# A change to a kernel

A Trainium2 kernel in raw Bass. Each change is traced through the code before it is run; then its result is given, and at the end why.

## The inputs

The reference program's inputs, by name, type and shape:

~~~text
x: float32 [8, 1024, 640]
ctx_2048: float32 [8, 64, 1024]
fside_Bx4x4_0: float32 [8, 4, 4]
L0_xattn_w_q: float32 [640, 640]
L0_xattn_w_k: float32 [1024, 640]
L0_xattn_w_v: float32 [1024, 640]
L0_xattn_w_k_ip: float32 [1024, 640]
L0_xattn_w_v_ip: float32 [1024, 640]
L0_xattn_w_out: float32 [640, 640]
L0_xattn_b_out: float32 [640]
~~~

## The kernel

This version passes the check below. Parts that the changes do not touch are left out, as marked.

~~~python
from contextlib import ExitStack
import concourse.bass as bass
from concourse import mybir
F32 = mybir.dt.float32
F32R = mybir.dt.float32r
ACT = mybir.ActivationFunctionType
ALU = mybir.AluOpType
AX = mybir.AxisListType
P = 128
HEADS, DH = 20, 32
NIP = 8
BOXES = 4
NEG = -10000.0
GRID = 32
GQ = 512
GT = GQ // P
LINE = 64
RING = 4
LOADS = 7
WRING = 5
Q_AHEAD = 2
def attention_kernel(nc, xT_dram, textT, ipT, bbox, w_q, w_k, w_v, w_k_ip, w_v_ip, w_out, b_out, grid_x, grid_y, outT):
    B, D, S = xT_dram.shape
    C, TT = textT.shape
    TI = ipT.shape[1]
    NTEXT = TT // B
    KEYS = NTEXT + NIP
    KD, KC = D // P, C // P
    GPB = S // GQ
    NG = B * GPB
    TPB = S // P
    HPT = P // DH
    PAIRS = HEADS // 2
    HP = P // 2
    CW = HPT * KEYS
# ... lines 36 to 40 left out
    x_half = xT_dram.rearrange("b (k p) (h q) -> h b p k q", p=P, q=GQ)
    out_half = outT.rearrange("b (m p) (h q) -> h b m p q", p=P, q=GQ)
    k_scratch = nc.dram_tensor("k_scratch", (P, B, KD * KEYS), F32).ap()
    v_scratch = nc.dram_tensor("v_scratch", (TT, D), F32).ap()
    v_ip_scratch = nc.dram_tensor("v_ip_scratch", (TI, D), F32).ap()
    whole = ExitStack()
    with whole:
        def sb(name, shape, dt=F32, stack=whole):
            return stack.enter_context(nc.sbuf_tensor(name, shape, dt))
        def sem(name):
            return whole.enter_context(nc.semaphore(name))
        bank = [whole.enter_context(nc.psum_tensor(f"bank{i}", [P, 512], F32)) for i in range(8)]
        ident = sb("ident", [P, P])
        wq_hi, wq_lo = sb("wq_hi", [P, KD, D], F32R), sb("wq_lo", [P, KD, D], F32R)
        wo_hi, wo_lo = sb("wo_hi", [P, KD, D], F32R), sb("wo_lo", [P, KD, D], F32R)
        xin = sb("xin", [P, 2, KD, GQ])
        xT_hi, xT_lo = sb("xT_hi", [P, KD * GQ], F32R), sb("xT_lo", [P, KD * GQ], F32R)
        qT_hi, qT_lo = sb("qT_hi", [P, KD, GQ], F32R), sb("qT_lo", [P, KD, GQ], F32R)
        k_hi, k_lo = sb("k_hi", [P, KD, HPT, KEYS], F32R), sb("k_lo", [P, KD, HPT, KEYS], F32R)
        k_raw = sb("k_raw", [P, KD, KEYS])
        mask = sb("mask", [P, B * TPB, NIP])
        bias = sb("bias", [P, LINE])
        v_raw = sb("v_raw", [P, D])
# ... lines 64 to 69 left out
        q_ready, q_hi_done, q_lo_done = sem("q_ready"), sem("q_hi_done"), sem("q_lo_done")
        k_zeroed, k_raw_loaded, k_hi_built, k_built = (sem(n) for n in ("k_zeroed", "k_raw_loaded", "k_hi_built", "k_built"))
        l_bank = bank[6:8]
# ... lines 73 to 75 left out
        def three(dst, a_hi, a_lo, b_hi, b_lo, first, last):
            nc.tensor.matmul(dst, a_hi, b_hi, start=first, stop=False)
            nc.tensor.matmul(dst, a_hi, b_lo, start=False, stop=False)
            return nc.tensor.matmul(dst, a_lo, b_hi, start=False, stop=last)
        def x_tile(t, k):
            return t[:, k * GQ:(k + 1) * GQ]
# ... lines 82 to 86 left out
        def q_steps(pe, g, m, k0=0, k1=KD):
            cols = slice(m * P, (m + 1) * P)
            for k in range(k0, k1):
                if m == 0:
                    pe.wait_ge(xT_lo_done, KD * g + k + 1)
                ins = three(l_bank[(m + 1) % 2][:], wq_hi[:, k, cols], wq_lo[:, k, cols], x_tile(xT_hi, k), x_tile(xT_lo, k), k == 0, k == KD - 1)
            if k1 == KD:
                ins.then_inc(q_ready, 1)
        def q_hi_part(act, g, m):
            act.wait_ge(q_ready, KD * g + m + 1)
            nc.scalar.activation(qT_hi[:, m, :], l_bank[(m + 1) % 2][:], ACT.Copy).then_inc(q_hi_done, 1)
        def q_lo_part(dve, g, m):
            dve.wait_ge(q_hi_done, KD * g + m + 1)
            nc.vector.tensor_tensor(qT_lo[:, m, :], l_bank[(m + 1) % 2][:], qT_hi[:, m, :].bitcast(F32), ALU.subtract).then_inc(q_lo_done, 1)
        def k_head(t, j):
            return t[j * DH:(j + 1) * DH, :, j, :]
        def k_hi_part(act, b, raw=None):
            if raw is None:
# ... lines 105 to 108 left out
        def k_lo_part(dve, b, raw=None):
            raw = k_raw[:] if raw is None else raw
# ... lines 111 to 113 left out
        def load_k(sp, b):
            sp.dma_start(k_raw[:].rearrange("p m k -> p (m k)"), k_scratch[:, b, :]).then_inc(k_raw_loaded, 16)
        s_bank, t_bank, v_bank = bank[0:4], bank[2:4], bank[4:6]
        v_raw_loaded, v_zeroed, v_lo_zeroed, v_hi_built, v_built = (
            sem(n) for n in ("v_raw_loaded", "v_zeroed", "v_lo_zeroed", "v_hi_built", "v_built"))
        score_ready, pT_ready, pv_ready, out_ready = (sem(n) for n in ("score_ready", "pT_ready", "pv_ready", "out_ready"))
        score_copied, exp_done, res_done, pT_hi_done, pv_moved, oT_hi_done = (
            sem(n) for n in ("score_copied", "exp_done", "res_done", "pT_hi_done", "pv_moved", "oT_hi_done"))
        max_done, sum_done, inv_done, pT_lo_done, pv_added, out_done = (
            sem(n) for n in ("max_done", "sum_done", "inv_done", "pT_lo_done", "pv_added", "out_done"))
        mask_added, max_subbed, prob_done, oT_lo_done = (sem(n) for n in ("mask_added", "max_subbed", "prob_done", "oT_lo_done"))
        last_max_subbed, last_prob_done = sem("last_max_subbed"), sem("last_prob_done")
        stored = [sem("stored0"), sem("stored1")]
# ... lines 127 to 131 left out
        def subtract_top(eng, t):
            for n, (k0, k1) in enumerate(SPANS):
                s = tile(t)[:, :, k0:k1]
                ins = eng.tensor_tensor(s, s, top[:, t, n, :].unsqueeze(2).broadcast_to([P, HEADS, k1 - k0]), ALU.subtract)
            return ins
        def scale_by_inv(eng, t):
            for n, (k0, k1) in enumerate(SPANS):
                s = tile(t)[:, :, k0:k1]
                ins = eng.tensor_tensor(s, s, inv[:, t, n, :].unsqueeze(2).broadcast_to([P, HEADS, k1 - k0]), ALU.mult)
            return ins
        def score_unit(pe, g, n, b, new_batch):
            if n < 2:
                wait(pe, score_copied, UNITS * g)
            elif n < 4:
                wait(pe, pT_lo_done, PAIRS * g)
            else:
                pe.wait_ge(score_copied, UNITS * g + n - 3)
            if n == 0 and new_batch:
                pe.wait_ge(k_built, HPT * (b + 1))
            for half in range(2):
                t, m = divmod(2 * n + half, KD)
                if t == 0:
                    pe.wait_ge(q_lo_done, KD * g + m + 1)
                q_cols = slice(t * P, (t + 1) * P)
                keys = [k[:, m, :, :].rearrange("p j k -> p (j k)") for k in (k_hi, k_lo)]
                ins = three(s_bank[n % 4][:, half * CW:(half + 1) * CW], qT_hi[:, m, q_cols], qT_lo[:, m, q_cols], *keys, True, True)
            ins.then_inc(score_ready, 1)
# ... lines 159 to 161 left out
        def exponentials(act, g, t, shared):
            if shared and t == GT - 1:
                act.wait_ge(last_max_subbed, shared)
# ... lines 165 to 167 left out
        def maxima(dve, g, t):
            dve.wait_ge(mask_added, GT * g + t + 1)
            for n, (k0, k1) in enumerate(SPANS):
                ins = nc.vector.tensor_reduce(top[:, t, n, :], tile(t)[:, :, k0:k1], AX.X, ALU.max)
            ins.then_inc(max_done, 1)
        def sums(dve, g, t):
            dve.wait_ge(exp_done, GT * g + t + 1)
            for span, (k0, k1) in enumerate(SPANS):
                nc.vector.tensor_reduce(total[:, t, span, :], tile(t)[:, :, k0:k1], AX.X, ALU.add).then_inc(sum_done, 1)
            dve.wait_ge(sum_done, 2 * (GT * g + t + 1))
            nc.vector.reciprocal(inv[:, t, :, :], total[:, t, :, :]).then_inc(inv_done, 1)
        def add_mask(pool, g, t):
# ... lines 180 to 182 left out
            nc.gpsimd.tensor_tensor(ip, ip, m, ALU.add).then_inc(mask_added, 1)
# ... lines 184 to 190 left out
        with setup:
            tails = sb("tails", [P, KC, 2, TI], F32R, setup)
            ipT_parts = sb("ipT_parts", [P, KC, 2, TI], F32R, setup)
            w_raw = sb("w_raw", [P, LOADS, D], F32, setup)
            k_ip = sb("k_ip", [TI, D], F32, setup)
            boxes = sb("boxes", [P, B * BOXES, 4], F32, setup)
            inside_x = sb("inside_x", [P, 4, B * BOXES], F32, setup)
            inside = sb("inside", [P, B, BOXES, TPB], F32, setup)
# ... lines 199 to 201 left out
            v_text = sb("v_text", [P, BLOCKS, D], F32, setup)
            v_ip, v_ip_lo, v_tail_lo = (sb(n, [TI, D], F32, setup) for n in ("v_ip", "v_ip_lo", "v_tail_lo"))
            gx, gy = grid[:, 0:1], grid[:, 1:1 + TPB]
            ctx_raw = prob[:, 0:RING * (TT + TI)].rearrange("p (r t) -> p r t", r=RING)
            k_all = prob[:, RING * (TT + TI):RING * (TT + TI) + B * KD * KEYS].rearrange("p (b m k) -> p b m k", b=B, m=KD)
            in_y0 = RING * (TT + TI) + B * KD * KEYS
            inside_y = prob[:, in_y0:in_y0 + 2 * B * BOXES * TPB].rearrange("p (e n t) -> p e n t", e=2, t=TPB)
            any_in = inside_y[:, 1, 0:B, :]
# ... lines 210 to 220 left out
            weights = {"v": w_v, "k": w_k, "v_ip": w_v_ip, "k_ip": w_k_ip, "q": w_q, "out": w_out}
            key_chunks = [c for c in chunks if c[0] in ("k", "k_ip")]
            value_chunks = chunks[V0:WO0]
            def split_dst(c):
# ... lines 225 to 227 left out
                if name == "out":
                    return wo_hi[:, k, :], wo_lo[:, k, :]
                return place(name, k)
            def place(name, k):
                if name in ("k", "k_ip"):
# ... lines 233 to 235 left out
                    return wo_hi[:, s - RING, :], wo_lo[:, s - RING, :]
                s = value_chunks.index((name, k)) % WRING
                return wo_hi[:, s, :], wo_lo[:, s, :]
            ctx_loaded = [sem(f"ctx_loaded{i}") for i in range(RING)]
            w_loaded = [sem(f"w_loaded{i}") for i in range(LOADS)]
# ... lines 241 to 252 left out
                c = chunks.index((name, k))
                eng.wait_ge(w_lo_done[c % 2], c // 2 + 1)
            K_IP_BANKS = ((5, 0, 512), (6, 512, D))
            V_IP_BANKS = ((6, 0, 512), (7, 512, D))
            WIDE, NARROW = 416, D - 416
            def v_pieces(i):
                b0 = 3 * (i // 2)
                if i % 2 == 0:
                    return (b0, 0, 0, WIDE), (b0 + 1, 0, WIDE, D)
                return (b0 + 1, NARROW, 0, NARROW), (b0 + 2, 0, NARROW, D)
            with nc.Block() as block:
                @block.sync
                def _(sp):
                    def load_chunk(c):
# ... lines 267 to 273 stand in the diff
                        sp.dma_start(ctx_raw[:, k % RING, 0:TT], textT[k * P:(k + 1) * P, :]).then_inc(ctx_loaded[k % RING], 16)
                        sp.dma_start(ctx_raw[:, k % RING, TT:TT + TI], ipT[k * P:(k + 1) * P, :]).then_inc(ctx_loaded[k % RING], 16)
                    for c in range(V0):
                        name, k = chunks[c]
                        load_chunk(c)
                        if name == ("k" if k < KC - 1 else "k_ip"):
                            load_ctx(k)
                        if (name, k) == ("k_ip", RING - 1):
                            sp.dma_start(bias[:, 0:KD], b_out).then_inc(small_loaded, 16)
                            sp.dma_start(boxes[:].rearrange("p n f -> p (n f)"),
                                         bbox.rearrange("(o b) m f -> o (b m f)", o=1).broadcast_to([P, B * BOXES * 4])).then_inc(small_loaded, 16)
                            sp.dma_start(gx, grid_x).then_inc(small_loaded, 16)
                            sp.dma_start(gy, grid_y).then_inc(small_loaded, 16)
                        if (name, k) == ("k", KC - 1):
                            sp.dma_start(xin[:, 0, :, :], x_half[0, 0]).then_inc(x_loaded[0], 16)
                    for c in range(V0, V0 + WRING):
                        load_chunk(c)
                    sp.dma_start(xin[:, 1, :, :], x_half[1, 0]).then_inc(x_loaded[1], 16)
                    for c in range(V0 + WRING, len(chunks)):
                        load_chunk(c)
                    sp.wait_ge(v_ip_added, 2)
                    sp.wait_ge(v_text_act, 1)
                    sp.wait_ge(v_text_dve, 1)
                    for h in range(2):
                        sp.dma_start(v_raw[h * KEYS:h * KEYS + NTEXT, :], v_text[0:NTEXT, 0, :]).then_inc(v_raw_loaded, 16)
                        sp.dma_start(v_raw[h * KEYS + NTEXT:(h + 1) * KEYS, :], v_ip[0:NIP, :]).then_inc(v_raw_loaded, 16)
                    sp.dma_start(v_ip_scratch, v_ip[:]).then_inc(v_stored, 16)
                    sp.wait_ge(v_text_act, 2)
                    sp.wait_ge(v_text_dve, 6)
                    sp.dma_start(v_scratch[0:(BLOCKS - 1) * P, :].rearrange("(i p) d -> p i d", p=P), v_text[:, 0:BLOCKS - 1, :]).then_inc(v_stored, 16)
                    sp.dma_start(v_scratch[(BLOCKS - 1) * P:TT, :], v_text[0:TAIL, BLOCKS - 1, :]).then_inc(v_stored, 16)
                    sp.wait_ge(v_raw_loaded, 64)
                    sp.wait_ge(v_stored, 48)
                @block.gpsimd
                def _(pool):
                    def lo_chunk(c):
                        hi, lo = split_dst(c)
                        pool.wait_ge(w_hi_done, c + 1)
                        nc.gpsimd.tensor_tensor(lo, w_raw[:, c % LOADS, :], hi.bitcast(F32), ALU.subtract).then_inc(w_lo_done[1], 1)
# ... lines 313 to 319 left out
                    ahead = [c for c in mine if c < V0 + WRING]
                    behind = [c for c in mine if V0 + WRING <= c < WO0]
                    for c in ahead:
# ... lines 323 to 329 left out
                    sub_max(pool, 0, 2, 1)
                    lo_chunk(behind[1])
                    sub_max(pool, 0, 3, 1)
                    lo_chunk(behind[2])
                    normalise(pool, 0, 0, 1)
                    lo_chunk(behind[3])
                    normalise(pool, 0, 1, 1)
                    for c in behind[4:]:
                        lo_chunk(c)
                    normalise(pool, 0, 2, 1)
                    normalise(pool, 0, 3, 1)
                    for c in mine:
                        if c >= WO0:
                            lo_chunk(c)
# ... lines 344 to 350 stand in the diff
                            wait(act, key_w_used, n - RING - WRING + 1)
                        elif name in ("v", "v_ip"):
                            n = value_chunks.index((name, k))
                            if n == 0:
                                act.wait_ge(k_ip_ready, len(K_IP_BANKS))
                                act.wait_ge(k_text_ready, KD)
                            wait(act, value_w_used, n - WRING + 1)
                        elif name == "out":
                            n = max(n for n in range(len(value_chunks)) if n % WRING == k)
                            if value_chunks[n] == ("v", KC - 1):
                                act.wait_ge(v_text_ready, 3 * BLOCKS // 2)
                            elif value_chunks[n] == ("v_ip", KC - 1):
                                act.wait_ge(v_ip_ready, len(V_IP_BANKS))
# ... lines 364 to 369 stand in the diff
                        if name == ("k" if k < KC - 1 else "k_ip"):
                            raw = ctx_raw[:, k % RING, :]
                            act.wait_ge(ctx_loaded[k % RING], 32 * (k // RING + 1))
                            nc.scalar.activation(ctxT_hi[:, k, :], raw[:, 0:TT], ACT.Copy).then_inc(ctx_hi_done, 1)
                            nc.scalar.activation(tails[:, k, 0, :], raw[:, TT - TAIL:TT], ACT.Copy)
                            nc.scalar.activation(ipT_parts[:, k, 0, :], raw[:, TT:TT + TI], ACT.Copy).then_inc(toks_hi_done, 1)
                        if name == "q":
                            if k == 0:
                                act.wait_ge(x_loaded[0], 16)
                            x_hi_part(act, 0, 0, k)
                    for n, (i, c0, c1) in enumerate(K_IP_BANKS):
                        act.wait_ge(k_ip_ready, n + 1)
                        nc.scalar.activation(k_ip_lo[:, c0:c1], bank[i][TI:P, 0:c1 - c0], ACT.Copy).then_inc(k_ip_moved, 1)
                    for m in range(0, KD, 2):
                        act.wait_ge(k_text_ready, m + 1)
                        nc.scalar.activation(k_all[:, :, m, 0:NTEXT], bank[m][:, 0:TT].rearrange("p (b k) -> p b k", b=B),
                                             ACT.Copy, scale=SCALE).then_inc(k_text_act, 1)
                    q_hi_part(act, 0, 0)
                    act.wait_ge(k_ipT_ready, 1)
                    nc.scalar.activation(k_all[:, :, :, NTEXT:KEYS].rearrange("p b m k -> p m b k"),
                                         bank[5][:, 0:KD * TI].rearrange("p (m b k) -> p m b k", b=B, k=NIP), ACT.Copy, scale=SCALE).then_inc(k_ipT_act, 1)
# ... lines 391 to 396 left out
                    for m in range(1, KD):
                        q_hi_part(act, 0, m)
# ... lines 399 to 420 left out
                        round_chunk(c + n)
                    exponentials(act, 0, 3, 0)
                    for c in range(c + 7, WO0 + 4):
                        round_chunk(c)
                    for n, (i, c0, c1) in enumerate(V_IP_BANKS):
                        act.wait_ge(v_ip_ready, n + 1)
                        nc.scalar.activation(v_ip_lo[:, c0:c1], bank[i][TI:P, 0:c1 - c0], ACT.Copy).then_inc(v_ip_moved, 1)
                    for i in range(2):
                        act.wait_ge(v_text_ready, 2 * i + 1)
                        wide, = (p for p in v_pieces(i) if p[3] - p[2] == WIDE)
                        nc.scalar.activation(v_text[:, i, wide[2]:wide[3]], bank[wide[0]][:, wide[1]:wide[1] + WIDE], ACT.Copy).then_inc(v_text_act, 1)
                    act.wait_ge(v_text_ready, 3 * BLOCKS // 2)
                    act.wait_ge(v_text_dve, BLOCKS - 1)
                    for i, at, c0, c1 in v_pieces(BLOCKS - 1):
# ... lines 435 to 441 stand in the diff
                        hi, lo = split_dst(c)
                        dve.wait_ge(w_hi_done, c + 1)
                        nc.vector.tensor_tensor(lo, w_raw[:, c % LOADS, :], hi.bitcast(F32), ALU.subtract).then_inc(w_lo_done[0], 1)
                    def step(ins, n):
                        ins.then_inc(mask_step, 1)
                        dve.wait_ge(mask_step, n)
                    def find_inside():
                        def edge(f, cols=None):
                            e = boxes[:, :, f]
                            return e if cols is None else e.unsqueeze(2).broadcast_to([P, B * BOXES, cols])
                        dve.wait_ge(small_loaded, 64)
                        y_all = gy.unsqueeze(1).broadcast_to([P, B * BOXES, TPB])
                        nc.vector.tensor_scalar(inside_x[:, 0, :], edge(0), gx, None, ALU.is_le)
                        nc.vector.tensor_scalar(inside_x[:, 1, :], edge(2), gx, None, ALU.is_ge)
# ... lines 456 to 460 left out
                        nc.vector.tensor_tensor(ins_all, inside_y[:, 0, :, :], inside_x[:, 0, :].unsqueeze(2).broadcast_to([P, B * BOXES, TPB]), ALU.mult).then_inc(mask_step, 1)
                    def make_mask():
                        dve.wait_ge(mask_step, 4)
                        step(nc.vector.tensor_reduce(any_in, inside[:].rearrange("p b m t -> p b t m"), AX.X, ALU.max), 5)
                        mask_b = mask[:].rearrange("p (b t) k -> p b t k", b=B)
# ... lines 466 to 483 left out
                    for n, (i, c0, c1) in enumerate(K_IP_BANKS):
                        dve.wait_ge(k_ip_moved, n + 1)
                        nc.vector.tensor_tensor(k_ip[:, c0:c1], bank[i][0:TI, 0:c1 - c0], k_ip_lo[:, c0:c1], ALU.add).then_inc(k_ip_added, 1)
                    for m in range(1, KD, 2):
                        dve.wait_ge(k_text_ready, m + 1)
                        nc.vector.tensor_scalar(k_all[:, :, m, 0:NTEXT], bank[m][:, 0:TT].rearrange("p (b k) -> p b k", b=B),
                                                SCALE, None, ALU.mult).then_inc(k_text_dve, 1)
                    q_lo_part(dve, 0, 0)
                    k_lo_part(dve, 0, k_all[:, 0, :, :])
                    ahead = [c for c in mine if V0 <= c < V0 + WRING]
                    behind = [c for c in mine if V0 + WRING <= c < WO0]
                    for m in range(1, KD):
                        q_lo_part(dve, 0, m)
# ... lines 497 to 500 left out
                    for c in ahead:
# ... lines 502 to 515 left out
                    for n, c in enumerate(behind[4:]):
                        lo_chunk(c)
                        if n < 2:
                            x_lo_part(dve, 1, 1, 3 + n)
                    out_chunks = [c for c in mine if c >= WO0]
                    for c in out_chunks:
                        lo_chunk(c)
                    for n, (i, c0, c1) in enumerate(V_IP_BANKS):
                        dve.wait_ge(v_ip_moved, n + 1)
                        nc.vector.tensor_tensor(v_ip[:, c0:c1], bank[i][0:TI, 0:c1 - c0], v_ip_lo[:, c0:c1], ALU.add).then_inc(v_ip_added, 1)
                    for i in range(BLOCKS - 1):
                        dve.wait_ge(v_text_ready, 2 if i < 2 else 5)
                        for bk, at, c0, c1 in reversed(v_pieces(i)):
                            if c1 - c0 == NARROW or i == BLOCKS - 2:
                                nc.vector.tensor_copy(v_text[:, i, c0:c1], bank[bk][:, at:at + c1 - c0]).then_inc(v_text_dve, 1)
                    for n, (i, at, c0, c1) in enumerate(v_pieces(BLOCKS - 1)):
# ... lines 532 to 538 stand in the diff
                        wait_lo(pe, "k", k)
                        hi, lo = place("k", k)
                        for m in range(KD):
                            rows = slice(m * P, (m + 1) * P)
                            ins = three(bank[m][:, 0:TT], hi[:, rows], lo[:, rows], ctxT_hi[:, k, :], ctxT_lo[:, k, :], k == 0, k == KC - 1)
                            if k == KC - 1:
                                ins.then_inc(k_text_ready, 1)
                        if k < KC - 1:
                            ins.then_inc(key_w_used, 1)
                    def ip_tokens(name, k, banks, used, ready):
                        wait_lo(pe, name, k)
                        pe.wait_ge(toks_lo_done, k + 1)
                        toks = ipT_parts[:, k, :, :].rearrange("p s t -> p (s t)")
                        for n, (i, c0, c1) in enumerate(banks):
                            for part, w in enumerate(place(name, k)):
                                ins = nc.tensor.matmul(bank[i][:, 0:c1 - c0], toks, w[:, c0:c1], start=k == 0 and part == 0, stop=k == KC - 1 and part == 1)
                            if k == KC - 1:
                                ins.then_inc(ready, 1)
                        if k < KC - 1:
                            ins.then_inc(used, 1)
                    def text_values(k):
                        wait_lo(pe, "v", k)
                        hi, lo = place("v", k)
                        for n in (2, 3, 0, 1) if k < KC - 1 else range(BLOCKS):
                            if k == 0 and n % 2 == 0:
                                pe.wait_ge(score_copied, UNITS if n == 0 else UNITS - 2)
                            for i, at, c0, c1 in v_pieces(n):
                                first = k == 0 and at == 0
                                last = k == KC - 1 and not (n % 2 == 0 and c0 > 0)
                                dst = bank[i][:, at:at + c1 - c0]
                                if n < BLOCKS - 1:
                                    toks = slice(n * P, (n + 1) * P)
                                    ins = three(dst, ctxT_hi[:, k, toks], ctxT_lo[:, k, toks], hi[:, c0:c1], lo[:, c0:c1], first, last)
                                else:
                                    toks = tails[:, k, :, :].rearrange("p s t -> p (s t)")
                                    nc.tensor.matmul(dst, toks, hi[:, c0:c1], start=first, stop=False)
                                    ins = nc.tensor.matmul(dst, toks, lo[:, c0:c1], start=False, stop=last)
                                if last:
                                    ins.then_inc(v_text_ready, 1)
                        if k < KC - 1:
                            ins.then_inc(value_w_used, 1)
                    pe.wait_ge(ident_made, 1)
                    for n in range(20):
                        nc.tensor.transpose(bank[7][:, 0:P], ident[:], ident[:])
# ... lines 583 to 588 left out
                    for m in range(KD):
                        if m == 1:
                            pe.wait_ge(k_ip_added, 2)
                        elif m > 1:
                            pe.wait_ge(q_lo_done, m - 1)
                        for k in range(KD):
                            if m == 0:
                                wait_lo(pe, "q", k)
                            q_steps(pe, 0, m, k, k + 1)
                        if m == 0:
                            pe.wait_ge(ident_made, 1)
                            pe.wait_ge(k_ip_added, 2)
                            for n in range(KD):
                                ins = nc.tensor.transpose(bank[5][:, n * TI:(n + 1) * TI], k_ip[:, n * P:(n + 1) * P], ident[0:TI, 0:TI])
                            ins.then_inc(k_ipT_ready, 1)
                    for n in range(UNITS):
                        score_unit(pe, 0, n, 0, True)
                    for k in range(KC):
                        if k == 0:
                            pe.wait_ge(q_lo_done, KD)
# ... lines 609 to 617 stand in the diff
        pv_part = sb("pv_part", [P, GQ])
# ... lines 619 to 632 stand in the diff
            return v_raw[j * HP:(j + 1) * HP, :].rearrange("p (n c) -> p n c", n=PAIRS)[:, :, j * DH:(j + 1) * DH]
        with nc.Block() as block:
            @block.sync
            def _(sp):
                def load_v(b):
                    sp.wait_ge(v_built, 2 * b)
                    for h in range(2):
                        sp.dma_start(v_raw[h * KEYS:h * KEYS + NTEXT, :], v_scratch.rearrange("(b k) d -> b k d", b=B)[b]).then_inc(v_raw_loaded, 16)
                        sp.dma_start(v_raw[h * KEYS + NTEXT:(h + 1) * KEYS, :], v_ip_scratch.rearrange("(b k) d -> b k d", b=B)[b]).then_inc(v_raw_loaded, 16)
                def group(g, u, b, stores, loads):
                    if loads and u == 0:
                        sp.wait_ge(k_built, HPT * (b + 1))
                        load_k(sp, b + 1)
                    if loads and u == 1:
                        load_v(b + 1)
                    if loads:
                        sp.wait_ge(res_done, KD * (g + 1))
                        sp.wait_ge(xT_lo_done, KD * (g + 1))
                        sp.dma_start(xin[:, u, :, :], x_half[u, b + 1]).then_inc(x_loaded[u], 16)
                    if stores:
                        for m in range(KD):
                            store(g - 1, 1 - u, b if u else b - 1, m)
                def store(g, u, b, m):
                    sp.wait_ge(out_done, KD * g + m + 1)
                    sp.dma_start(out_half[u, b, m], res[:, u, m, :]).then_inc(stored[u], 16)
                group(0, 0, 0, False, True)
                group(1, 1, 0, True, True)
                with sp.Fori(1, B - 1) as b:
                    group(2 * b, 0, b, True, True)
# ... lines 662 to 671 stand in the diff
                    pool.wait_ge(oT_hi_done, KD * g + m + 1)
                    nc.gpsimd.tensor_tensor(oT_lo[:, m, :], o_raw[:, m % 2, :], oT_hi[:, m, :].bitcast(F32), ALU.subtract).then_inc(oT_lo_done, 1)
                def softmax(g, shared=0):
                    tiles = [(t, 1) for t in range(GT)] if not shared else [(t, 1 + t // (GT - 2)) for t in range(GT - 1)]
                    add_mask(pool, g, 0)
                    oT_part(g - 1, KD - 1)
                    add_mask(pool, g, 1)
                    add_mask(pool, g, 2)
                    for t, count in tiles:
                        sub_max(pool, g, t, count)
                        if t == 0:
                            add_mask(pool, g, 3)
                    for t, count in tiles:
                        normalise(pool, g, t, count)
                def first_residual(m):
                    if m == 0:
                        pool.wait_ge(x_loaded[0], 16)
                    nc.gpsimd.tensor_scalar(res[:, 0, m, :], xin[:, 0, m, :], bias[:, m:m + 1], None, ALU.add).then_inc(res_done, 1)
                def values(g, residuals=False):
                    for m in range(KD - 1):
                        if residuals:
                            first_residual(m)
                        oT_part(g, m)
                    if residuals:
                        first_residual(KD - 1)
                def group(g, shared=0):
                    softmax(g, shared)
                    values(g)
                nc.gpsimd.memset(v_parts[:, :, 0, :].bitcast(F32), 0.0).then_inc(v_zeroed, 1)
                values(0, True)
                group(1)
                with pool.Fori(1, B - 1) as b:
                    group(2 * b)
                    group(2 * b + 1)
                group(NG - 2)
                group(NG - 1, 1)
                oT_part(NG - 1, KD - 1)
            @block.scalar
            def _(act):
                def pT_part(g, p):
                    act.wait_ge(pT_ready, PAIRS * g + p + 1)
                    nc.scalar.activation(pT_hi[:, p % 2, :], t_bank[p % 2][:], ACT.Copy).then_inc(pT_hi_done, 1)
                def move_pv(g, p):
                    act.wait_ge(pv_ready, PAIRS * g + p + 1)
                    own, other = own_rows(p)
                    nc.scalar.activation(pv_part[own, :], v_bank[p % 2][other, :], ACT.Copy).then_inc(pv_moved, 1)
                def oT_part(g, m):
                    act.wait_ge(pv_added, PAIRS * g + 2 * m + 2)
                    nc.scalar.activation(oT_hi[:, m, :], o_raw[:, m % 2, :], ACT.Copy).then_inc(oT_hi_done, 1)
                def residual(g, u, b, m):
                    if m == 0:
                        wait(act, x_loaded[u], 16 * (b + 1))
                        wait(act, stored[u], 16 * KD * b)
                    nc.scalar.activation(res[:, u, m, :], xin[:, u, m, :], ACT.Identity, bias=bias[:, m:m + 1]).then_inc(res_done, 1)
                def v_hi_part(b):
                    act.wait_ge(v_zeroed, 1)
                    act.wait_ge(v_raw_loaded, 64 * (b + 1))
                    wait(act, pv_ready, PAIRS * GPB * b)
                    for j in range(2):
                        nc.scalar.activation(v_head(v_parts, 0, j), v_own(j), ACT.Copy).then_inc(v_hi_built, 1)
                def softmax(g, u, b, more, shared=0):
                    def split_x(k0, k1):
                        if more:
# ... lines 735 to 740 left out
                        copy_scores(act, g, n)
                        if n == 1:
                            oT_part(g - 1, KD - 1)
                    split_x(0, 3)
                    for t in range(GT):
                        exponentials(act, g, t, shared)
                        if t == 0:
                            split_x(3, KD)
                    for m in range(KD):
                        residual(g, u, b, m)
                    if u == 0:
                        v_hi_part(b)
                    elif more:
                        act.wait_ge(score_ready, UNITS * (g + 1))
                        k_hi_part(act, b + 1)
# ... lines 756 to 762 stand in the diff
                    pT_part(g, 1)
                    for s in range(KD):
# ... lines 765 to 771 stand in the diff
                            if p + 2 < PAIRS:
                                pT_part(g, p + 2)
# ... lines 774 to 781 stand in the diff
                    group(2 * b + 1, 1, b, True)
# ... lines 783 to 788 stand in the diff
                    dve.wait_ge(pT_hi_done, PAIRS * g + p + 1)
                    nc.vector.tensor_tensor(pT_lo[:, p % 2, :], t_bank[p % 2][:], pT_hi[:, p % 2, :].bitcast(F32), ALU.subtract).then_inc(pT_lo_done, 1)
                def add_pv(g, p):
                    m, own = p // 2, own_rows(p)[0]
                    if p % 2 == 0:
                        wait(dve, oT_lo_done, KD * g + max(m - 1, 0))
                    dve.wait_ge(pv_moved, PAIRS * g + p + 1)
                    nc.vector.tensor_tensor(o_raw[own, m % 2, :], v_bank[p % 2][own, :], pv_part[own, :], ALU.add).then_inc(pv_added, 1)
                def output(g, u, m, banks=l_bank):
                    if m == 0:
                        dve.wait_ge(res_done, KD * (g + 1))
                    dve.wait_ge(out_ready, KD * g + m + 1)
                    r = res[:, u, m, :]
                    nc.vector.tensor_tensor(r, banks[m % len(banks)][:], r, ALU.add).then_inc(out_done, 1)
# ... lines 803 to 807 left out
                def softmax(g, u, b, more, shared=0):
                    def split_x(k0, k1):
                        if more:
# ... lines 811 to 817 left out
                    if shared:
# ... lines 819 to 827 left out
                        for m in range(3, KD):
                            output(g - 1, 1 - u, m)
                        return
                    for t in range(GT):
                        split_x(t + 2, min(t + 3, KD))
                        if t in (1, 2):
                            output(g - 1, 1 - u, t + 1)
                        sums(dve, g, t)
                        if t not in (1, 2):
                            output(g - 1, 1 - u, t + 1)
                    if u == 0:
                        v_lo_part(b)
                    elif more:
                        k_lo_part(dve, b + 1)
# ... lines 842 to 855 stand in the diff
                            if p + 2 < PAIRS:
                                pT_part(g, p + 2)
                def group(g, u, b, more, shared=0):
# ... lines 859 to 874 stand in the diff
                    if p < 2:
                        pe.wait_ge(score_copied, UNITS * (g + 1))
                    else:
                        pe.wait_ge(pT_lo_done, PAIRS * g + p - 1)
                    for t in range(GT):
                        if p == 0 and shared and t == GT - 1:
                            pe.wait_ge(last_prob_done, shared)
                        elif p == 0:
                            pe.wait_ge(prob_done, GT * g + t + 1)
                        src = prob[:, t * SW + p * P:t * SW + (p + 1) * P]
                        ins = nc.tensor.transpose(t_bank[p % 2][:, t * P:(t + 1) * P], src, ident[:])
                    ins.then_inc(pT_ready, 1)
                def pv_pair(g, p, b, new_batch):
                    if p == 0 and new_batch:
                        pe.wait_ge(v_built, 2 * (b + 1))
                    wait(pe, pv_added, PAIRS * g + max(p - 1, 0))
                    pe.wait_ge(pT_lo_done, PAIRS * g + p + 1)
# ... lines 892 to 894 left out
                def out_tile(g, m):
                    if m >= 2:
                        pe.wait_ge(out_done, KD * g + m - 1)
                    else:
                        pe.wait_ge(q_lo_done, KD * (g + 2))
                    cols = slice(m * P, (m + 1) * P)
                    for k in range(KD):
                        if m == 0:
                            pe.wait_ge(oT_lo_done, KD * g + k + 1)
                        ins = three(l_bank[m % 2][:], wo_hi[:, k, cols], wo_lo[:, k, cols], oT_hi[:, k, :], oT_lo[:, k, :], k == 0, k == KD - 1)
                    ins.then_inc(out_ready, 1)
                def last_out(m, k):
                    g = NG - 1
                    pe.wait_ge(oT_lo_done, KD * g + k + 1)
# ... lines 909 to 919 stand in the diff
                    for m in range(KD):
                        out_tile(g - 1, m)
                    if more:
# ... lines 923 to 934 stand in the diff
                        for p in (2 * s, 2 * s + 1):
                            pv_pair(g, p, b, new_batch)
                            if p + 2 < PAIRS:
                                p_transpose(g, p + 2, shared)
                        if shared and s:
                            for m in range(KD - 1):
                                last_out(m, s - 1)
# ... lines 942 to 948 stand in the diff
                    group(2 * b + 1, b, False, True)
                group(NG - 2, B - 1, True, True)
                group(NG - 1, B - 1, False, False, 1)
                for k in range(KD - 1):
                    last_out(KD - 1, k)
                for m in range(KD):
                    last_out(m, KD - 1)
_WEIGHTS = ["L0_xattn_w_q", "L0_xattn_w_k", "L0_xattn_w_v", "L0_xattn_w_k_ip", "L0_xattn_w_v_ip", "L0_xattn_w_out"]
def kernel(**inputs):
    import numpy as np
    import concourse.bacc as bacc
    from concourse.bass_utils import run_bass_kernel_spmd
    x, ctx = np.asarray(inputs["x"]), np.asarray(inputs["ctx_2048"])
    width, seq = ctx.shape[2], x.shape[1]
    text = ctx.shape[1] - NIP
    line = np.arange(GRID, dtype=np.float32) * np.float32(1.0 / (GRID - 1))
    n = np.arange(seq).reshape(seq // P, P).T
    laid_out = {
        "xT": x.transpose(0, 2, 1),
        "textT": ctx[:, :text].transpose(2, 0, 1).reshape(width, -1),
        "ipT": ctx[:, text:].transpose(2, 0, 1).reshape(width, -1),
        "bbox": np.asarray(inputs["fside_Bx4x4_0"]),
        **{w: np.asarray(inputs[w]) for w in _WEIGHTS},
        "b_out": np.asarray(inputs["L0_xattn_b_out"]).reshape(-1, P).T,
# ... lines 973 to 985 left out
~~~

## The check

Each version is built for the chip and then run in the instruction-level simulator with its race detector on. The run must end, and the outputs must be finite and agree with the reference within bounds. A version can fail by a data race, a semaphore race, a deadlock, NaN or inf, wrong values, a read of memory that it has not written, or a refusal by the build. The simulator fills memory that was never written with NaN and refuses most reads of bytes that still belong to an earlier tile.

## Change 1, to the kernel above

~~~diff
--- before.py
+++ after.py
@@ -267,7 +267,8 @@
                         if c >= LOADS:
                             wait_lo(sp, *chunks[c - LOADS])
                         name, k = chunks[c]
-                        sp.dma_start(w_raw[:, c % LOADS, :], weights[name][k * P:(k + 1) * P, :]).then_inc(w_loaded[c % LOADS], 16)
+                        cols = slice(0, D // 2 if c == 0 else D)
+                        sp.dma_start(w_raw[:, c % LOADS, cols], weights[name][k * P:(k + 1) * P, cols]).then_inc(w_loaded[c % LOADS], 16)
                     def load_ctx(k):
                         if k >= RING:
                             sp.wait_ge(toks_lo_done, k - RING + 1)
@@ -344,7 +345,7 @@
                 @block.scalar
                 def _(act):
                     def round_chunk(c):
-                        act.wait_ge(w_loaded[c % LOADS], 16 * (c // LOADS + 1))
+                        act.wait_ge(w_loaded[c % LOADS], 16 * (c // LOADS + (2 if c % LOADS == 0 else 1)))
                         name, k = chunks[c]
                         if name in ("k", "k_ip"):
                             n = key_chunks.index((name, k))
@@ -364,6 +365,7 @@
                             else:
                                 act.wait_ge(value_w_used, n + 1)
                         nc.scalar.activation(split_dst(c)[0], w_raw[:, c % LOADS, :], ACT.Copy).then_inc(w_hi_done, 1)
+                    act.dma_start(w_raw[:, 0, D // 2:], w_k[0:P, D // 2:]).then_inc(w_loaded[0], 16)
                     for c in range(V0):
                         name, k = chunks[c]
                         round_chunk(c)
@@ -435,7 +437,6 @@
                         nc.scalar.activation(v_tail_lo[:, c0:c1], bank[i][TAIL:P, at:at + c1 - c0], ACT.Copy).then_inc(v_tail_moved, 1)
                     q_hi_part(act, 1, 0)
                     round_chunk(WO0 + 4)
-                    q_hi_part(act, 1, 1)
                 @block.vector
                 def _(dve):
                     def lo_chunk(c):
@@ -532,7 +533,6 @@
                         dve.wait_ge(v_tail_moved, n + 1)
                         nc.vector.tensor_tensor(v_text[0:TAIL, BLOCKS - 1, c0:c1], bank[i][0:TAIL, at:at + c1 - c0], v_tail_lo[:, c0:c1], ALU.add).then_inc(v_text_dve, 1)
                     q_lo_part(dve, 1, 0)
-                    q_lo_part(dve, 1, 1)
                 @block.tensor
                 def _(pe):
                     def text_keys(k):
@@ -609,9 +609,7 @@
                         ip_tokens("v_ip", k, V_IP_BANKS, value_w_used, v_ip_ready)
                         text_values(k)
                     pe.wait_ge(v_ip_added, len(V_IP_BANKS))
-                    for m in range(3):
-                        if m == 2:
-                            pe.wait_ge(q_lo_done, KD + 1)
+                    for m in range(Q_AHEAD):
                         q_steps(pe, 1, m)
         res = sb("res", [P, 2, KD, GQ])
         pT_hi, pT_lo = sb("pT_hi", [P, 2, GQ], F32R), sb("pT_lo", [P, 2, GQ], F32R)
@@ -619,14 +617,15 @@
         o_raw = sb("o_raw", [P, 2, GQ])
         oT_hi, oT_lo = sb("oT_hi", [P, KD, GQ], F32R), sb("oT_lo", [P, KD, GQ], F32R)
         v_parts = sb("v_parts", [P, PAIRS, 2, HP], F32R)
-        last_banks = [bank[i] for i in (6, 7, 0, 1, 2)]
+        last_banks = [bank[i] for i in (6, 7, 0, 1)]
+        last_halves = [(bank[2], slice(0, GQ // 2)), (bank[3], slice(GQ // 2, GQ))]
         def own_rows(p):
             return (slice(0, HP), slice(HP, P)) if p % 2 == 0 else (slice(HP, P), slice(0, HP))
-        def q_slot(s, ahead=Q_AHEAD):
-            rest = KD - ahead
-            return [(ahead + i // KD, i % KD) for i in range(s * rest, (s + 1) * rest)]
-        def q_finished(s, ahead=Q_AHEAD):
-            return [m for m, k in q_slot(s, ahead) if k == KD - 1]
+        def q_slot(s):
+            rest = KD - Q_AHEAD
+            return [(Q_AHEAD + i // KD, i % KD) for i in range(s * rest, (s + 1) * rest)]
+        def q_finished(s):
+            return [m for m, k in q_slot(s) if k == KD - 1]
         def v_head(t, part, j):
             return t[j * HP:(j + 1) * HP, :, part, j * DH:(j + 1) * DH]
         def v_own(j):
@@ -662,10 +661,13 @@
                     group(2 * b + 1, 1, b, True, True)
                 group(NG - 2, 0, B - 1, True, False)
                 group(NG - 1, 1, B - 1, True, False)
-                for m in range(KD):
+                for m in range(KD - 1):
                     store(NG - 1, 1, B - 1, m)
+                q = last_halves[0][1]
+                sp.wait_ge(out_done, KD * NG)
+                sp.dma_start(out_half[1, B - 1, KD - 1][:, q], res[:, 1, KD - 1, q]).then_inc(stored[1], 16)
                 for u in range(2):
-                    sp.wait_ge(stored[u], 16 * KD * NG // 2)
+                    sp.wait_ge(stored[u], 16 * (KD * NG // 2 + u))
             @block.gpsimd
             def _(pool):
                 def oT_part(g, m):
@@ -756,7 +758,7 @@
                     if more:
                         for m in range(Q_AHEAD):
                             q_hi_part(act, g + 1, m)
-                def values(g, u, b, more, ahead=Q_AHEAD, build=False):
+                def values(g, u, b, more, build=False):
                     pT_part(g, 0)
                     if build:
                         v_hi_part(b)
@@ -765,7 +767,7 @@
                         if s:
                             oT_part(g, s - 1)
                         if more:
-                            for m in q_finished(s, ahead):
+                            for m in q_finished(s):
                                 q_hi_part(act, g + 1, m)
                         for p in (2 * s, 2 * s + 1):
                             move_pv(g, p)
@@ -774,8 +776,8 @@
                 def group(g, u, b, more, shared=0):
                     softmax(g, u, b, more, shared)
                     values(g, u, b, more)
-                q_hi_part(act, 1, 2)
-                values(0, 0, 0, True, 3, True)
+                q_hi_part(act, 1, 1)
+                values(0, 0, 0, True, True)
                 group(1, 1, 0, True)
                 with act.Fori(1, B - 1) as b:
                     group(2 * b, 0, b, True)
@@ -783,6 +785,9 @@
                 group(NG - 2, 0, B - 1, True)
                 group(NG - 1, 1, B - 1, False, 1)
                 oT_part(NG - 1, KD - 1)
+                q = last_halves[1][1]
+                act.wait_ge(out_done, KD * NG + 1)
+                act.dma_start(out_half[1, B - 1, KD - 1][:, q], res[:, 1, KD - 1, q]).then_inc(stored[1], 16)
             @block.vector
             def _(dve):
                 def pT_part(g, p):
@@ -842,14 +847,14 @@
                     if more:
                         for m in range(Q_AHEAD):
                             q_lo_part(dve, g + 1, m)
-                def values(g, more, ahead=Q_AHEAD, build=False):
+                def values(g, more, build=False):
                     pT_part(g, 0)
                     if build:
                         v_lo_part(0)
                     pT_part(g, 1)
                     for s in range(KD):
                         if more:
-                            for m in q_finished(s, ahead):
+                            for m in q_finished(s):
                                 q_lo_part(dve, g + 1, m)
                         for p in (2 * s, 2 * s + 1):
                             add_pv(g, p)
@@ -859,16 +864,20 @@
                     softmax(g, u, b, more, shared)
                     values(g, more)
                 nc.vector.memset(v_parts[:, :, 1, :].bitcast(F32), 0.0).then_inc(v_lo_zeroed, 1)
-                q_lo_part(dve, 1, 2)
-                values(0, True, 3, True)
+                q_lo_part(dve, 1, 1)
+                values(0, True, True)
                 group(1, 1, 0, True)
                 with dve.Fori(1, B - 1) as b:
                     group(2 * b, 0, b, True)
                     group(2 * b + 1, 1, b, True)
                 group(NG - 2, 0, B - 1, True)
                 group(NG - 1, 1, B - 1, False, 1)
-                for m in range(KD):
+                for m in range(KD - 1):
                     output(NG - 1, 1, m, last_banks)
+                for n, (bk, q) in enumerate(last_halves):
+                    dve.wait_ge(out_ready, KD * NG + n)
+                    r = res[:, 1, KD - 1, q]
+                    nc.vector.tensor_tensor(r, bk[:, 0:q.stop - q.start], r, ALU.add).then_inc(out_done, 1)
             @block.tensor
             def _(pe):
                 def p_transpose(g, p, shared):
@@ -909,11 +918,12 @@
                     if k == 0 and m < 2:
                         pe.wait_ge(out_done, KD * g)
                     elif k == 0 and m == KD - 1:
-                        pe.wait_ge(pT_lo_done, PAIRS * (g + 1) - 1)
+                        pe.wait_ge(pT_lo_done, PAIRS * (g + 1))
                     cols = slice(m * P, (m + 1) * P)
-                    ins = three(last_banks[m][:], wo_hi[:, k, cols], wo_lo[:, k, cols], oT_hi[:, k, :], oT_lo[:, k, :], k == 0, k == KD - 1)
-                    if k == KD - 1:
-                        ins.then_inc(out_ready, 1)
+                    for bk, q in [(last_banks[m], slice(0, GQ))] if m < KD - 1 else last_halves:
+                        ins = three(bk[:, 0:q.stop - q.start], wo_hi[:, k, cols], wo_lo[:, k, cols], oT_hi[:, k, q], oT_lo[:, k, q], k == 0, k == KD - 1)
+                        if k == KD - 1:
+                            ins.then_inc(out_ready, 1)
                 def scores(g, b, new_batch, more):
                     for n in range(UNITS):
                         score_unit(pe, g, n, b, new_batch)
@@ -923,12 +933,12 @@
                         for m in range(Q_AHEAD):
                             wait(pe, out_done, KD * g - (1 if m == 0 else 0))
                             q_steps(pe, g + 1, m)
-                def values(g, b, new_batch, more, shared=0, ahead=Q_AHEAD):
+                def values(g, b, new_batch, more, shared=0):
                     p_transpose(g, 0, shared)
                     p_transpose(g, 1, shared)
                     for s in range(KD):
                         if more:
-                            for m, k in q_slot(s, ahead):
+                            for m, k in q_slot(s):
                                 if k == 0:
                                     pe.wait_ge(q_lo_done, KD * (g + 1) + m - 1)
                                 q_steps(pe, g + 1, m, k, k + 1)
@@ -942,7 +952,7 @@
                 def group(g, b, new_batch, more, shared=0):
                     scores(g, b, new_batch, more)
                     values(g, b, new_batch, more, shared)
-                values(0, 0, True, True, ahead=3)
+                values(0, 0, True, True)
                 group(1, 0, False, True)
                 with pe.Fori(1, B - 1) as b:
                     group(2 * b, b, True, True)
~~~

### Trace

1. The hunks in order.
 - load_chunk: chunk 0 loads only columns 0 to D//2 of `w_raw` slot 0, on `w_loaded[0]`.
 - round_chunk: for slot 0 the wait becomes 16*(c//LOADS+2).
 - ACT: a new DMA brings the right half of `w_k[0:P]` into slot 0.
 - Setup, ACT, DVE and PE: `q_hi_part(1,1)` and `q_lo_part(1,1)` go, and PE computes m=0,1 of group 1 instead of m=0,1,2.
 - `last_banks` shrinks to banks 6,7,0,1. `last_halves` is new (bank 2 and bank 3, 256 query columns each). `q_slot` and `q_finished` lose `ahead`.
 - SP: the last store becomes a half store, and the final wait on `stored[1]` grows by 16.
 - ACT: `values` loses `ahead`, `q_hi_part(1,1)` comes before it, and a tail DMA carries the second half.
 - DVE: the same `values` change, and the output of m=4 is split in two.
 - PE: `last_out` waits `PAIRS*(g+1)` and loops over the halves; `values` loses `ahead`.

2. Constants. D = 20*32 = 640, so KD = 5. PAIRS = 10, and the halves of a weight row are 320 columns.

3. Weight load. Can ACT round chunk 0 before both halves land? `w_loaded[0]` gets 16 from SP and 16 from ACT; `act.wait_ge` for c=0 is 16*(0+2) = 32, the full total. For c=7 it is 16*(1+2) = 48, for c=14 it is 64. Could chunk 7's increments fill in for chunk 0's missing ones? SP issues chunk 7 only after `wait_lo(sp, *chunks[0])`. That follows the subtraction for chunk 0, which waits `w_hi_done`, which follows the wait for 32. So no increment of chunk 7 can fall under that wait. Slots 1 to 6 keep one DMA per round and +1. The Trainium skill's DMA page warns of two DMAs in flight sharing one semaphore; here the only wait over the pair asks for their complete sum, so that hazard closes.

4. Does the ACT DMA fetch the right matrix? The list `chunks` is in left-out lines. The loader calls `load_ctx(k)` after name "k" for k < KC-1, which fits ("k", 0) as chunk 0, though it does not prove it. The bytes written are columns 320 to 639 of slot 0, disjoint from SP's. ACT issues this DMA before its first round_chunk, so no wait on itself blocks it.

5. Group 1 queries in setup. PE runs `q_steps(pe, 1, 0)` into `l_bank[1]` = bank 7 and m=1 into bank 6. Both follow `pe.wait_ge(v_ip_added, 2)`, after DVE's last reads of banks 6 and 7. `q_ready` reaches 7. ACT handles m=0 in setup (waits 6) and m=1 at the start of block two (waits 7), and DVE likewise. The dropped wait `q_lo_done, KD + 1` guarded m=2's write to bank 7. Is that guard gone? In `values` the slot (2,0) has `q_lo_done >= KD*(0+1)+2-1` = 6, the same number, so bank 7 is guarded.

6. The slots by hand. rest = 3. s=0 gives (2,0),(2,1),(2,2). s=1 gives (2,3),(2,4),(3,0). s=2 gives (3,1) to (3,3). s=3 gives (3,4),(4,0),(4,1). s=4 gives (4,2) to (4,4). All fifteen steps occur once. q_finished is [], [2], [], [3], [4]. At s=1, (3,0) waits for 7, which is `q_lo_part(1,1)`, issued on DVE in block two before `values`. At s=3, (4,0) waits for 8, the lo part of m=2, which ACT and DVE take at s=1, before that slot's pairs. PE has issued (2,4) by then, so no cycle forms. `qT_hi[:, 1, :]` is overwritten only after `q_ready` 7, and PE issued those matmuls after group 0's scores. MATMULs complete in program order, as the Trainium skill's TensorE page states.

7. Signatures. ACT `values(0, 0, 0, True, True)` binds build=True. DVE `values(0, True, True)` binds build=True. PE `values(0, 0, True, True)` binds new_batch and more. The inner calls in `group` pass no `ahead`. `v_hi_part` and `v_lo_part` still follow pair 0's transposition part on both engines.

8. Last tile, PE side. Bank 2 and bank 3 are `t_bank`. Bank 2's last transposition is p=8, bank 3's is p=9. Does the wait cover p=9? `pT_lo_done >= PAIRS*(g+1)` is all ten lo parts, each after its hi part, so both readers of bank 3 are finished. `pv_pair` for p=9 already waits for that count earlier on PE, so the new wait cannot hang. During `values` only `range(KD-1)` runs, so m=4 never touches banks 2 and 3 while transposes live there.

9. Accumulation. For m=4, k=0 starts each half in its own bank and k=4 stops it; k=1 to 3 accumulate. Groups of other m stay open at the same time in banks 6,7,0,1, so no start clears another's bits. The operand `oT_hi[:, k, q]` is [128,256] and the destination `bk[:, 0:256]`, so shapes agree. `last_banks[4]` is not evaluated when m = 4, because the conditional picks `last_halves`.

10. Counts at the end. For g = NG-1, `out_ready` goes to KD*NG-1 after m=3, then KD*NG after bank 2 and KD*NG+1 after bank 3. DVE waits KD*NG+n for n=0,1, a match. DVE reads bank 2 while PE may write bank 3: different banks, so no collision. `output` for m=0..3 uses `banks[m % 4]` = 6,7,0,1, matching PE's index.

11. Stores. `out_done` after m=3 is KD*NG-1, then KD*NG and KD*NG+1. SP's half 0 waits KD*NG and reads columns 0:256 while DVE may still write 256:512, disjoint bytes. ACT waits KD*NG+1 and sends the other half. DRAM targets are the disjoint query ranges of `out_half[1, B-1, 4]`. Could ACT stall before it? It only has `oT_part(NG-1, 4)` ahead, which needs `pv_added`, so no cycle.

12. Final wait. `stored[1]` totals KD*NG//2 - 1 whole stores plus two halves, so 16*(KD*NG//2 + 1), which is u=1's figure. `stored[0]` is unchanged. The residual waits on `stored[u]` run earlier with b at most B-1, before either half is issued. SP's wait needs both queues' completions in full, so neither DMA can be substituted.

13. Legality and space. ACT may issue plain DMAs through the hardware path, and both new ones are same-dtype copies. No tensor is added or enlarged, and PSUM stays at eight banks. DVE reads one PSUM and one SBUF operand with fp32 output to SBUF.

14. Weighing. No suspicion reached a failure. The riskiest new access is PE's write of bank 3 by the second half of tile 4, closed by `pe.wait_ge(pT_lo_done, PAIRS * (g + 1))`. The next is the split load of chunk 0, closed by the wait for 32. What remains open is the unseen order of `chunks`. The forecast is a pass.

Verdict before the run: it passes the check (chance of passing: 93 in 100).

### Result

The version passed the check. It also gave the right result on a Trainium2 chip.

## Why change 1 passed

A near version failed with a data race:

~~~text
PsumBankConflict: PSUM bank conflict (core 0): DVE READ(bank2) and the earlier PE WRITE(bank2) both use PSUM bank 2, partitions 0-31, and nothing orders them: the earlier instruction is PE instruction #4708 and engine DVE is only synchronized with PE instructions through #4705.
Prior Instruction I-5384 :  PE Matmult out=[dt.float32@bank2_set+256:[[512, 128], [1, 256]]] in=[dt.float32r@oT_hi_set+2304:[[2560, 128], [1, 256]], dt.float32r@wo_lo_set+3072:[[3200, 128], [1, 128]]] start_tensor_calc=False stop_tensor_calc=True tile_size=(128, 128) tile_position=(0, 0)  update:S[out_ready]++1
[cut]
~~~

From that version to this one (the hunks that bear on the fault; 2 others are left out):

~~~diff
--- before.py
+++ after.py
@@ -618,6 +618,6 @@
         oT_hi, oT_lo = sb("oT_hi", [P, KD, GQ], F32R), sb("oT_lo", [P, KD, GQ], F32R)
         v_parts = sb("v_parts", [P, PAIRS, 2, HP], F32R)
-        last_banks = [bank[i] for i in (6, 7, 0, 1, 2)]
-        HALVES = (slice(0, GQ // 2), slice(GQ // 2, GQ))
+        last_banks = [bank[i] for i in (6, 7, 0, 1)]
+        last_halves = [(bank[2], slice(0, GQ // 2)), (bank[3], slice(GQ // 2, GQ))]
         def own_rows(p):
             return (slice(0, HP), slice(HP, P)) if p % 2 == 0 else (slice(HP, P), slice(0, HP))
@@ -873,8 +875,8 @@
                 for m in range(KD - 1):
                     output(NG - 1, 1, m, last_banks)
-                for n, q in enumerate(HALVES):
+                for n, (bk, q) in enumerate(last_halves):
                     dve.wait_ge(out_ready, KD * NG + n)
                     r = res[:, 1, KD - 1, q]
-                    nc.vector.tensor_tensor(r, last_banks[KD - 1][:, q], r, ALU.add).then_inc(out_done, 1)
+                    nc.vector.tensor_tensor(r, bk[:, 0:q.stop - q.start], r, ALU.add).then_inc(out_done, 1)
             @block.tensor
             def _(pe):
@@ -917,13 +919,10 @@
                         pe.wait_ge(out_done, KD * g)
                     elif k == 0 and m == KD - 1:
-                        pe.wait_ge(pT_lo_done, PAIRS * (g + 1) - 1)
+                        pe.wait_ge(pT_lo_done, PAIRS * (g + 1))
                     cols = slice(m * P, (m + 1) * P)
-                    ins = three(last_banks[m][:], wo_hi[:, k, cols], wo_lo[:, k, cols], oT_hi[:, k, :], oT_lo[:, k, :], k == 0, k == KD - 1)
-                    if k == KD - 1:
-                        ins.then_inc(out_ready, 1)
-                def last_halves():
-                    k, cols = KD - 1, slice((KD - 1) * P, D)
-                    for q in HALVES:
-                        three(last_banks[KD - 1][:, q], wo_hi[:, k, cols], wo_lo[:, k, cols], oT_hi[:, k, q], oT_lo[:, k, q], False, q is HALVES[1]).then_inc(out_ready, 1)
+                    for bk, q in [(last_banks[m], slice(0, GQ))] if m < KD - 1 else last_halves:
+                        ins = three(bk[:, 0:q.stop - q.start], wo_hi[:, k, cols], wo_lo[:, k, cols], oT_hi[:, k, q], oT_lo[:, k, q], k == 0, k == KD - 1)
+                        if k == KD - 1:
+                            ins.then_inc(out_ready, 1)
                 def scores(g, b, new_batch, more):
                     for n in range(UNITS):
@@ -963,7 +962,6 @@
                 for k in range(KD - 1):
                     last_out(KD - 1, k)
-                for m in range(KD - 1):
+                for m in range(KD):
                     last_out(m, KD - 1)
-                last_halves()
 _WEIGHTS = ["L0_xattn_w_q", "L0_xattn_w_k", "L0_xattn_w_v", "L0_xattn_w_k_ip", "L0_xattn_w_v_ip", "L0_xattn_w_out"]
 def kernel(**inputs):
~~~

The easiest place to break is the final tile, where DVE adds the first half while PE still computes the second. `dve.wait_ge(out_ready, KD * NG + n)` lets DVE start at n=0 once the first half's third matmul is done. PE is then free to run the second half's matmuls. `last_halves = [(bank[2], ...), (bank[3], ...)]` puts that write in bank 3, so the two engines never share a bank.

The near version kept both halves in `last_banks[KD - 1]`, which is bank 2. Its message names PE's write at `bank2_set+256`, with `oT_hi_set+2304` (4*512+256) and `wo_lo_set+3072` (4*640+512). That is the third matmul of `three` for k=4, second half, PE #4708. DVE was ordered only through #4705, which is three matmuls earlier and so ends the first half. Columns 0 to 255 and 256 to 511 are disjoint, yet they collide. The Trainium skill's PSUM page states the rule: two engines may not use one bank and quadrant at once, disjoint columns included. The message applies it as well.

Bank 3 also held the transposes of odd pairs. They are finished by `pe.wait_ge(pT_lo_done, PAIRS * (g + 1))`, and `pv_pair` for p=9 had already waited for that count.

The trace in hindsight. The forecast was right. Step 10 decided it: DVE on bank 2 while PE writes bank 3, "different banks, so no collision". Steps 8 and 9 supplied the reuse of bank 3 and the separate accumulation starts. Step 14 ranked the transposes in bank 3 as the riskiest access, but the near run shows that the shared bank of step 10 was the sharper risk. Step 4 rested on the left-out `chunks` order; the correct output settles that chunk 0 is ("k", 0). Step 2 took D = 640 from the constants, and the message's stride of 3200 = 5*640 confirms it. The pass and the chip run leave no doubt of the trace open.

To carry over. When an output tile is split so that one engine drains the first part while PE still writes the next, check that the parts lie in different PSUM banks, since disjoint columns of one bank still collide. Then check that each newly used bank's earlier readers are waited for.
